# A change to a kernel

A Trainium2 kernel in Tile for eight cores. Each change is traced through the code before it is run; then its result is given, and at the end why.

## The inputs

From the reference program:

~~~python
kernel_name = 'mk_macaron_d1_jaxref_r8_404431'
~~~

The reference program's inputs, by name, type and shape, before any split over the cores:

~~~text
L0_attn_x: bfloat16 [1, 1024, 256]
L0_attn_W_c: bfloat16 [256, 64]
L0_attn_W_cp: bfloat16 [256, 192]
L0_attn_W_qc: bfloat16 [192, 2048]
L0_attn_W_qr: bfloat16 [192, 1024]
L0_attn_W_kc: bfloat16 [64, 2048]
L0_attn_W_kr: bfloat16 [256, 64]
L0_attn_W_v: bfloat16 [64, 2048]
L0_attn_W_o: bfloat16 [2048, 256]
L0_attn_W_idx: bfloat16 [256, 1024]
L0_attn_W_gate: bfloat16 [256, 8]
L0_attn_W_sq: bfloat16 [128, 128]
L0_attn_W_sk: bfloat16 [128, 128]
L0_attn_W_sv: bfloat16 [128, 128]
L0_attn_W_iout: bfloat16 [128, 256]
L0_ffn_gate_w: bfloat16 [8, 256]
L0_ffn_expert_w: bfloat16 [8, 256, 256]
L0_ffn_expert_b: bfloat16 [8, 256]
~~~

## The kernel

This version passes the check below.

~~~python
import numpy as np
import ml_dtypes
import concourse.bass as bass
from concourse import mybir
G = [list(range(8))]
F32, BF, FH = mybir.dt.float32, mybir.dt.bfloat16, mybir.dt.float16
A = mybir.AluOpType
AF = mybir.ActivationFunctionType
AX = mybir.AxisListType
SCALE = 1.0 / np.sqrt(192.0)
NEG = -1.0e30
def input_shard_spec():
    cols = (None, ("core_a", "core_b", "hbm"))
    return {
        "L0_attn_W_qc": cols,
        "L0_attn_W_qr": cols,
        "L0_attn_W_kc": cols,
        "L0_attn_W_v": cols,
        "L0_attn_W_o": (("core_a", "core_b", "hbm"), None),
        "L0_attn_W_idx": cols,
    }
def _as32(a):
    return np.ascontiguousarray(a).view(np.float32)
def _tables():
    inv = 1.0 / 10000.0 ** (np.arange(0, 64, 2).astype(np.float32) / 64)
    fr = np.outer(np.arange(1024, dtype=np.float32), inv)
    cos, sin = np.cos(fr).astype(np.float32), np.sin(fr).astype(np.float32)
    cc = np.concatenate([cos, cos], 1)
    ss = np.concatenate([-sin, sin], 1)
    tab = np.zeros((8, 128, 264), np.float32)
    sel = np.zeros((8, 8, 128), np.float32)
    for r in range(8):
        t = 8 * np.arange(128) + r
        kt = np.zeros((128, 256), np.float16)
        kt[64:, 0:128] = cc[t].T * SCALE
        kt[64:, 128:256] = ss[t].T * SCALE
        tab[r, :, 0:128] = _as32(kt)
        tab[r, :, 128:192] = _as32(np.concatenate([cc[t], ss[t]], 1).astype(np.float16))
        q = 8 * (np.arange(128) % 16) + r
        key = 8 * (np.arange(128) % 16) + np.arange(128) // 16
        mask = np.where(key[None, :] > q[:, None], NEG, 0.0).astype(ml_dtypes.bfloat16)
        tab[r, :, 192:256] = _as32(mask)
        tab[r, :, 256:264] = 128 * np.arange(8)[None, :] + np.arange(128)[:, None]
        sel[r, r, :] = 1.0
    st = np.zeros((128, 128), np.float32)
    st[:, 0:64] = _as32(np.eye(128).astype(ml_dtypes.bfloat16))
    st[:, 64:128] = _as32(np.eye(128).astype(np.float16))
    return tab, sel, st
def kernel(tc, ins, outs):
    nc = tc.nc
    x = ins["L0_attn_x"]
    out = outs[0]
    tab_np, sel_np, st_np = _tables()
    tab_d = nc.inline_tensor(tab_np, name="tabs")
    st_d = nc.inline_tensor(st_np, name="statics")
    sel_d = nc.inline_tensor(sel_np, name="sels")
    with (
        tc.sbuf_pool(name="sb", bufs=1) as sb,
        tc.sbuf_pool(name="wk", bufs=3) as wk,
        tc.psum_pool(name="pa", bufs=1) as pa4,
        tc.psum_pool(name="ps", bufs=2) as ps,
        tc.manual_schedule(),
    ):
        turn = [0]
        def psS():
            turn[0] ^= 1
            k = 1 - turn[0]
            return pa4.tile([128, 1024], F32, name=f"psS{k}", tag=f"S{k}", bufs=1, offset=4096 * k)
        def psY(k, dt=F32):
            return pa4.tile([128, 512 if dt == F32 else 1024], dt, name=f"psY{k}", tag=f"Y{k}", bufs=1, offset=2048 * k)
        def psT(dt=FH):
            return ps.tile([128, 512 if dt == F32 else 1024], dt, name="psT", tag="T", bufs=2)
        def psO(dt=F32):
            return ps.tile([128, 512 if dt == F32 else 1024], dt, name="psO", tag="O", bufs=1)
        def psX(dt=F32):
            return ps.tile([128, 512 if dt == F32 else 1024], dt, name="psX", tag="X", bufs=1)
        nc.scalar.preload_act_table_set("natural_log_exp_and_others")
        we = sb.tile([128, 16, 256], BF, name="we")
        wev = ins["L0_ffn_expert_w"].rearrange("e (h o) d -> o (e h) d", h=2)
        def load_we(eng, j):
            eng.dma_start(out=we[:, 4 * j:4 * j + 4, :], in_=wev[:, 4 * j:4 * j + 4, :])
        xb = sb.tile([128, 256], BF, name="xb")
        xv = x[0].rearrange("(k r) d -> k r d", r=8)
        eb = sb.tile([8, 256], BF, name="eb")
        gw = sb.tile([8, 256], BF, name="gw")
        st = sb.tile([128, 128], F32, name="st")
        load_we(nc.sync, 0)
        nc.scalar.dma_start(out=st[:], in_=st_d[:, :])
        load_we(nc.scalar, 1)
        nc.scalar.dma_start(out=gw[:], in_=ins["L0_ffn_gate_w"][:, :])
        nc.scalar.dma_start(out=eb[:], in_=ins["L0_ffn_expert_b"][:, :])
        pid = nc.sync.partition_id()
        mine = bass.ds(pid, 1)
        nc.sync.dma_start(out=xb[:], in_=xv[:, mine, :].rearrange("k a d -> k (a d)"))
        load_we(nc.sync, 2)
        load_we(nc.sync, 3)
        wqc = sb.tile([96, 2, 2, 128], BF, name="wqc")
        nc.scalar.dma_start(out=wqc[:], in_=ins["L0_attn_W_qc"].rearrange("(c p) (g n) -> p c g n", p=96, g=2))
        wkv = sb.tile([64, 2, 2, 128], BF, name="wkv")
        for j, n in enumerate(("L0_attn_W_kc", "L0_attn_W_v")):
            nc.sync.dma_start(out=wkv[:, j], in_=ins[n].rearrange("p (g n) -> p g n", g=2))
        wqr = sb.tile([96, 2, 2, 64], BF, name="wqr")
        nc.sync.dma_start(out=wqr[:], in_=ins["L0_attn_W_qr"].rearrange("(c p) (g n) -> p c g n", p=96, g=2))
        wo = sb.tile([128, 2, 256], BF, name="wo")
        nc.sync.dma_start(out=wo[:], in_=ins["L0_attn_W_o"].rearrange("(g p) n -> p g n", p=128))
        tab = sb.tile([128, 264], F32, name="tab")
        nc.sync.dma_start(out=tab[:], in_=tab_d[mine].rearrange("a p c -> (a p) c"))
        selm = sb.tile([8, 128], F32, name="selm")
        nc.sync.dma_start(out=selm[:], in_=sel_d[mine].rearrange("a p c -> (a p) c"))
        wz = sb.tile([128, 512], BF, name="wz")
        nc.vector.memset(wz[:], 0.0)
        idb = st[:, 0:64].bitcast(BF)
        idh = st[:, 64:128].bitcast(FH)
        idf = sb.tile([128, 128], F32, name="idf")
        nc.gpsimd.tensor_copy(idf[:], idb)
        wk_in = sb.tile([128, 2, 128], BF, name="wk_in")
        nc.gpsimd.dma_start(out=wk_in[:, :, 0:64], in_=ins["L0_attn_W_c"].rearrange("(c p) n -> p c n", p=128))
        nc.gpsimd.dma_start(out=wk_in[:, :, 64:128], in_=ins["L0_attn_W_kr"].rearrange("(c p) n -> p c n", p=128))
        wcp = sb.tile([128, 2, 192], BF, name="wcp")
        nc.gpsimd.dma_start(out=wcp[:], in_=ins["L0_attn_W_cp"].rearrange("(c p) n -> p c n", p=128))
        wgt = sb.tile([128, 2, 8], BF, name="wgt")
        nc.gpsimd.dma_start(out=wgt[:], in_=ins["L0_attn_W_gate"].rearrange("(c p) n -> p c n", p=128))
        wio = sb.tile([128, 128], BF, name="wio")
        widx = sb.tile([128, 2, 128], BF, name="widx")
        wsss = sb.tile([128, 3, 128], BF, name="wsss")
        def late_loads():
            nc.gpsimd.dma_start(out=wio[:], in_=ins["L0_attn_W_iout"][:, 0:128])
            nc.gpsimd.dma_start(out=widx[:], in_=ins["L0_attn_W_idx"].rearrange("(c p) n -> p c n", p=128))
            for j, n in enumerate(("L0_attn_W_sq", "L0_attn_W_sk", "L0_attn_W_sv")):
                nc.gpsimd.dma_start(out=wsss[:, j, :], in_=ins[n][:, :])
        late_loads()
        tokid = tab[:, 256:264]
        ktab = tab[64:128, 0:128].bitcast(FH)
        qtab = tab[:, 128:192].bitcast(FH)
        qcos, qsin = qtab[:, 0:64], qtab[:, 64:128]
        maskb = tab[:, 192:256].bitcast(BF)
        ones128 = sb.tile([128, 128], BF, name="ones128")
        nc.vector.memset(ones128[:], 1.0)
        onesh = sb.tile([8, 128], FH, name="onesh")
        nc.vector.memset(onesh[:], 1.0)
        epst = sb.tile([128, 1], F32, name="epst")
        nc.vector.memset(epst[:], 1e-5)
        V = sb.tile([128, 8, 65], FH, name="V")
        pw = psO()
        def fill(k, n=512, to=None):
            to = pw[:, 0:n] if to is None else to
            for _ in range(k):
                nc.tensor.matmul(to, lhsT=wz[:, 0:128], rhs=wz[:, 0:to.shape[-1]], start=True, stop=True)
        fill(5)
        fill(1, 256)
        def ln_stats(src, n, act=True):
            stats = sb.tile([128, 6], F32, name=f"stats{n}")
            nc.vector.bn_stats(out=stats[:], in_=src)
            mv = sb.tile([128, 2], F32, name=f"mv{n}")
            nc.vector.bn_aggr(out=mv[:], in_=stats[:])
            rstd = sb.tile([128, 1], F32, name=f"rstd{n}")
            if act:
                ln_act(mv, rstd)
            return mv, rstd
        def ln_act(mv, rstd):
            nc.scalar.activation(out=rstd[:], in_=mv[:, 1:2], func=AF.Ln, bias=epst[:])
            nc.scalar.activation(out=rstd[:], in_=rstd[:], func=AF.Exp, scale=-0.5)
        def ln_apply(dst, src, mv, rstd):
            nc.vector.tensor_scalar(out=dst, in0=src, scalar1=mv[:, 0:1], scalar2=rstd[:],
                                    op0=A.subtract, op1=A.mult)
        def tr2(src, n, dt=FH):
            p = psT(dt)
            for c in range(2):
                nc.tensor.transpose(p[:, c * 128:(c + 1) * 128], src[:, c * 128:(c + 1) * 128],
                                    idh if dt == FH else idb)
            t = sb.tile([128, 2, 128], dt, name=f"tr{n}")
            nc.vector.tensor_copy(t[:].rearrange("p c t -> p (c t)"), p[:, 0:256])
            return t
        def gating(L, r, n):
            m8 = sb.tile([128, 8], F32, name=f"m8{n}")
            nc.vector.max(out=m8[:], in_=L)
            nm = sb.tile([128, 1], F32, name=f"nm{n}")
            nc.vector.tensor_scalar(out=nm[:], in0=m8[:, 0:1], scalar1=r, scalar2=-1.0, op0=A.mult, op1=A.mult)
            E = sb.tile([128, 8], F32, name=f"E{n}")
            nc.scalar.activation(out=E[:], in_=L, func=AF.Exp, bias=nm[:], scale=r)
            def rest():
                wm = sb.tile([128, 8], F32, name=f"wm{n}")
                den = sb.tile([128, 1], F32, name=f"den{n}")
                nc.vector.scalar_tensor_tensor(out=wm[:], in0=L, scalar=m8[:, 1:2], in1=E[:],
                                               op0=A.is_ge, op1=A.mult, accum_out=den[:])
                nc.vector.reciprocal(out=den[:], in_=den[:])
                w = sb.tile([128, 8], F32, name=f"w{n}")
                nc.vector.tensor_scalar(out=w[:], in0=wm[:], scalar1=den[:], scalar2=0.5, op0=A.mult, op1=A.mult)
                return w
            return rest
        class Moe:
            def __init__(self, n):
                self.n = n
                self.ys = {}
                self.t = sb.tile([128, 8, 256], FH, name=f"moet{n}")
                self.acc = None
            def accum(self):
                if self.acc is None:
                    self.acc = psO()
                return self.acc
            def src(self, e):
                if e in self.ys and e >= 4:
                    return self.ys[e][:, 0:256]
                if e < 4 and e not in self.ys:
                    self.ys[e] = psY(e)
                b = e % 4 if 4 not in self.ys else e % 6
                return self.ys[b][:, 256 * (e // 4):256 * (e // 4) + 256]
            def dense(self, es, xT):
                for e in es:
                    for c in range(2):
                        nc.tensor.matmul(self.src(e), lhsT=xT[:, c, :], rhs=weT[:, c, 256 * e:256 * e + 256],
                                         start=(c == 0), stop=(c == 1))
            def wh(self, w):
                self.whs = sb.tile([128, 8], FH, name=f"wh{self.n}")
                nc.vector.tensor_copy(self.whs[:], w[:])
            def whT_mm(self, p=None):
                self.whp = psX(FH) if p is None else p
                nc.tensor.transpose(self.whp[0:8, 0:128], self.whs[:], idh)
            def whT_cp(self):
                self.whTs = sb.tile([8, 128], FH, name=f"whT{self.n}")
                nc.vector.tensor_copy(self.whTs[:], self.whp[0:8, 0:128])
            def whT(self):
                self.whT_mm()
                self.whT_cp()
            def bias(self, start, stop=False):
                nc.tensor.matmul(self.accum()[:, 0:256], lhsT=self.whTs[:], rhs=eb[:], start=start, stop=stop)
            def evac(self, es, w):
                for e in es:
                    if e % 2 == 0:
                        nc.vector.tensor_scalar(out=self.t[:, e, :], in0=self.src(e), scalar1=w[:, e:e + 1],
                                                scalar2=None, op0=A.mult)
                    else:
                        nc.scalar.activation(out=self.t[:, e, :], in_=self.src(e), func=AF.Copy, scale=w[:, e:e + 1])
            def sum(self, es, last=False):
                for e in es:
                    nc.tensor.matmul(self.accum()[:, 0:256], lhsT=idh, rhs=self.t[:, e, :], start=False, stop=last)
        weT = sb.tile([128, 2, 2048], BF, name="weT")
        def tr_we(j, ps2):
            for c in range(2):
                for b in range(4):
                    nc.tensor.transpose(ps2[c][:, b * 128:(b + 1) * 128], we[:, 4 * j + b, c * 128:(c + 1) * 128], idb)
        def cp_we(j, c, ps2):
            if c == 0:
                nc.vector.tensor_copy(weT[:, 0, j * 512:(j + 1) * 512], ps2[0][:, 0:512])
            else:
                nc.scalar.copy(out=weT[:, 1, j * 512:(j + 1) * 512], in_=ps2[1][:, 0:512])
        t0 = (psT(BF), psT(BF))
        tr_we(0, t0)
        cp_we(0, 0, t0)
        cp_we(0, 1, t0)
        gwp = psX(BF)
        for c in range(2):
            nc.tensor.transpose(gwp[:, c * 8:(c + 1) * 8], gw[:, c * 128:(c + 1) * 128], idb[0:8, 0:8])
        gwT = sb.tile([128, 2, 8], BF, name="gwT")
        nc.vector.tensor_copy(gwT[:].rearrange("p c t -> p (c t)"), gwp[:, 0:16])
        mv1, r1 = ln_stats(xb[:], "1")
        xT0 = sb.tile([128, 2, 128], BF, name="xT0")
        px = psO(BF)
        for c in range(2):
            nc.tensor.transpose(px[:, c * 128:(c + 1) * 128], xb[:, c * 128:(c + 1) * 128], idb)
        nc.vector.tensor_copy(xT0[:].rearrange("p c t -> p (c t)"), px[:, 0:256])
        lg = psX()
        for c in range(2):
            nc.tensor.matmul(lg[:, 0:8], lhsT=ones128[:], rhs=gwT[:, c, :], start=(c == 0), stop=(c == 1))
        t1 = (psY(2, BF), psY(3, BF))
        tr_we(1, t1)
        for c in range(2):
            nc.tensor.matmul(lg[:, 8:16], lhsT=xT0[:, c, :], rhs=gwT[:, c, :], start=(c == 0), stop=(c == 1))
        lgs = sb.tile([128, 8], F32, name="lgs")
        nc.vector.tensor_copy(lgs[:], lg[:, 0:8])
        nmu = sb.tile([128, 1], F32, name="nmu")
        nc.vector.tensor_scalar(out=nmu[:], in0=mv1[:, 0:1], scalar1=-1.0, scalar2=None, op0=A.mult)
        L1 = sb.tile([128, 8], F32, name="L1")
        nc.vector.scalar_tensor_tensor(out=L1[:], in0=lgs[:], scalar=nmu[:], in1=lg[:, 8:16],
                                       op0=A.mult, op1=A.add)
        xh1 = sb.tile([128, 256], FH, name="xh1")
        ln_apply(xh1[:], xb[:], mv1, r1)
        cp_we(1, 1, t1)
        px = psO(FH)
        for c in range(2):
            nc.tensor.transpose(px[:, c * 128:(c + 1) * 128], xh1[:, c * 128:(c + 1) * 128], idh)
        gate1 = gating(L1[:], r1[:], "1")
        xT1 = sb.tile([128, 2, 128], FH, name="xT1")
        nc.vector.tensor_copy(xT1[:].rearrange("p c t -> p (c t)"), px[:, 0:256])
        cp_we(1, 0, t1)
        t2 = (psT(BF), psT(BF))
        tr_we(2, t2)
        m1 = Moe("1")
        m1.dense((0, 1), xT1)
        w1 = gate1()
        t3 = (psX(BF), psO(BF))
        tr_we(3, t3)
        cp_we(2, 1, t2)
        cp_we(2, 0, t2)
        m1.dense((2, 3), xT1)
        cp_we(3, 1, t3)
        m1.evac((0, 1), w1)
        cp_we(3, 0, t3)
        p = psT(BF)
        for g in range(2):
            for c in range(2):
                nc.tensor.transpose(p[:, (g * 2 + c) * 96:(g * 2 + c + 1) * 96], wqc[:, c, g, :], idb[0:96, 0:96])
        for g in range(2):
            for j in range(2):
                nc.tensor.transpose(p[:, 384 + (g * 2 + j) * 64:384 + (g * 2 + j + 1) * 64], wkv[:, j, g, :],
                                    idb[0:64, 0:64])
        wT = sb.tile([128, 768], BF, name="wT")
        m1.dense((4, 5), xT1)
        m1.evac((2, 3), w1)
        m1.wh(w1)
        nc.vector.tensor_copy(wT[:, 0:640], p[:, 0:640])
        QWm = sb.tile([96, 2, 2, 128], FH, name="QWm")
        for c in range(2):
            nc.gpsimd.tensor_copy(
                QWm[:, c, :, 64:128].rearrange("p h (two j) -> p h two j", two=2),
                wqr[:, c].rearrange("p h (j two) -> p h two j", two=2))
        nc.tensor.matmul(m1.accum()[:, 0:256], lhsT=idb, rhs=xb[:], start=True, stop=False)
        m1.sum((0, 1))
        m1.dense((6, 7), xT1)
        m1.whT_mm()
        m1.evac((4, 5), w1)
        pq0 = psT(F32)
        for g in range(2):
            for c in range(2):
                nc.tensor.matmul(pq0[0:96, (c * 2 + g) * 64:(c * 2 + g + 1) * 64],
                                 lhsT=wT[:, (g * 2 + c) * 96:(g * 2 + c + 1) * 96],
                                 rhs=wT[:, 384 + g * 128:384 + g * 128 + 64], start=True, stop=True)
        m1.sum((2, 3, 4, 5))
        m1.evac((6, 7), w1)
        m1.whT_cp()
        m1.sum((6, 7))
        m1.bias(False, True)
        x1p = m1.acc[:, 0:256]
        p = psT(BF)
        nc.tensor.transpose(p[:, 0:128], wio[:], idb)
        nc.scalar.copy(out=QWm[:, :, :, 0:64], in_=pq0[0:96, 0:256].rearrange("p (c h n) -> p c h n", c=2, h=2))
        Mm = sb.tile([128, 256], FH, name="Mm")
        Nr = sb.tile([128, 256], FH, name="Nr")
        MA = sb.tile([128, 8, 256], FH, name="MA")
        pm = psY(0)
        pn = psY(1)
        for g in range(2):
            nc.tensor.matmul(pm[64 * g:64 * g + 64, 0:256], lhsT=wT[:, 384 + g * 128 + 64:384 + g * 128 + 128],
                             rhs=wo[:, g, :], start=True, stop=True)
        mv2, r2 = ln_stats(x1p, "2", act=False)
        x1 = sb.tile([128, 256], F32, name="x1")
        nc.scalar.copy(out=x1[:], in_=x1p)
        ln_act(mv2, r2)
        nc.scalar.copy(out=wT[:, 640:768], in_=p[:, 0:128])
        nc.scalar.activation(out=Mm[:], in_=pm[:, 0:256], func=AF.Copy, scale=float(1.0 / SCALE))
        for g in range(2):
            nc.tensor.matmul(pn[:, 0:256], lhsT=wT[:, 640:768], rhs=wo[:, g, :], start=(g == 0), stop=(g == 1))
        fill(3, to=psY(2))
        wkx = sb.tile([128, 2, 192], BF, name="wkx")
        nc.gpsimd.tensor_copy(wkx[:, :, 0:64], wk_in[:, :, 0:64])
        wkr = wk_in[:, :, 64:128].rearrange("p c (j two) -> p c two j", two=2)
        nc.gpsimd.tensor_copy(wkx[:, :, 64:128].rearrange("p c (two j) -> p c two j", two=2), wkr)
        for u in range(2):
            nc.gpsimd.tensor_copy(wkx[:, :, 128 + 32 * u:160 + 32 * u], wkr[:, :, 1 - u, :])
        wg32 = sb.tile([128, 2, 8], F32, name="wg32")
        nc.gpsimd.tensor_copy(wg32[:], wgt[:])
        nc.gpsimd.memset(V[:, :, 64:65], 1.0)
        QW = sb.tile([96, 8, 512], FH, name="QW")
        with tc.collective(replica_groups=G, shared_outs=[QW[:]], sems=1, stream="w") as cc:
            (recv,) = cc.sems
            inc = cc.remote_dma_broadcast_einops(QW[:], QWm[:].rearrange("p c h n -> p (c h n)"),
                                                 remote_sem=recv, repeat="R p f -> S p R f")
            cc.wait_inc(recv, inc, acquire=[QW[:]])
        xh2 = sb.tile([128, 256], FH, name="xh2")
        ln_apply(xh2[:], x1[:], mv2, r2)
        xT2 = tr2(xh2, "x2")
        pk = psX()
        pkr = psT(F32)
        for c in range(2):
            nc.tensor.matmul(pkr[64:128, 0:128], lhsT=wkx[:, c, 64:128], rhs=xT2[:, c, :], start=(c == 0), stop=(c == 1))
        for c in range(2):
            nc.tensor.matmul(pkr[64:128, 128:256], lhsT=wkx[:, c, 128:192], rhs=xT2[:, c, :],
                             start=(c == 0), stop=(c == 1))
        for c in range(2):
            nc.tensor.matmul(pk[0:64, 0:128], lhsT=wkx[:, c, 0:64], rhs=xT2[:, c, :], start=(c == 0), stop=(c == 1))
        pc = psT(F32)
        cpT = sb.tile([96, 2, 128], FH, name="cpT")
        for m in range(2):
            for c in range(2):
                nc.tensor.matmul(pc[0:96, m * 128:(m + 1) * 128], lhsT=wcp[:, c, m * 96:(m + 1) * 96],
                                 rhs=xT2[:, c, :], start=(c == 0), stop=(c == 1))
        kT = sb.tile([128, 128], FH, name="kT")
        kt1 = sb.tile([128, 2, 128], F32, name="kt1")
        nc.scalar.activation(out=kT[0:64, :], in_=pk[0:64, 0:128], func=AF.Copy, scale=float(SCALE))
        nc.vector.tensor_tensor(out=kt1[64:128].rearrange("p a t -> p (a t)"), in0=pkr[64:128, 0:256], in1=ktab,
                                op=A.mult)
        nc.vector.tensor_tensor(out=kT[64:128, :], in0=kt1[64:128, 0, :], in1=kt1[64:128, 1, :], op=A.add)
        nc.scalar.copy(out=Nr[:], in_=pn[:, 0:256])
        nc.scalar.copy(out=cpT[:].rearrange("p c t -> p (c t)"), in_=pc[0:96, 0:256])
        KA = sb.tile([128, 8, 128], FH, name="KA")
        with tc.collective(replica_groups=G, shared_outs=[KA[:]], sems=1, stream="k") as cc:
            (recv,) = cc.sems
            inc = cc.remote_dma_broadcast_einops(KA[:], kT[:], remote_sem=recv, repeat="R p f -> S p R f")
            cc.wait_inc(recv, inc, acquire=[KA[:]])
        with tc.collective(replica_groups=G, shared_outs=[MA[:]], sems=1, stream="m") as cc:
            (recv,) = cc.sems
            inc = cc.remote_dma_broadcast_einops(MA[:], Mm[:], remote_sem=recv, repeat="R p f -> S p R f")
            cc.wait_inc(recv, inc, acquire=[MA[:]])
        xh32 = sb.tile([128, 256], F32, name="xh32")
        xT32 = sb.tile([128, 2, 128], F32, name="xT32")
        gT = sb.tile([8, 128], F32, name="gT")
        GA = sb.tile([8, 8, 128], F32, name="GA")
        XA = sb.tile([128, 8, 256], FH, name="XA")
        gp = {}
        def gates1():
            gp[0] = p = psX(F32)
            for c in range(2):
                nc.tensor.transpose(p[:, c * 128:(c + 1) * 128], xh32[:, c * 128:(c + 1) * 128], idf[:])
        def gates2():
            nc.scalar.copy(out=xT32[:].rearrange("p c t -> p (c t)"), in_=gp[0][:, 0:256])
        def gates3():
            gp[1] = pg = psX()
            for c in range(2):
                nc.tensor.matmul(pg[0:8, 0:128], lhsT=wg32[:, c, :], rhs=xT32[:, c, :], start=(c == 0), stop=(c == 1))
        def gates4():
            nc.scalar.copy(out=gT[:], in_=gp[1][0:8, 0:128])
            with tc.collective(replica_groups=G, shared_outs=[GA[:], XA[:]], sems=1, stream="x") as cc:
                (recv,) = cc.sems
                inc = cc.remote_dma_broadcast_einops(GA[:], gT[:], remote_sem=recv, repeat="R p f -> S p R f")
                inc += cc.remote_dma_broadcast_einops(XA[:], xh2[:], remote_sem=recv, repeat="R p f -> S p R f")
                cc.wait_inc(recv, inc, acquire=[GA[:], XA[:]])
        qT = sb.tile([128, 2, 8, 8, 16], FH, name="qT")
        QWv = QW[:].rearrange("p R (c g f) -> p c g R f", c=2, g=2)
        PQ = {}
        QT = {}
        def q_mm(g, s):
            PQ[g, s] = psY(2 * g + s)
            for c in range(2):
                nc.tensor.matmul(PQ[g, s][:], lhsT=cpT[:, c, :], rhs=QWv[:, c, g, 4 * s:4 * s + 4, :],
                                 start=(c == 0), stop=(c == 1))
        def q_evac(g, s):
            QT[g, s] = qtok = wk.tile([128, 4, 128], FH, name="qtok", bufs=4)
            nc.scalar.copy(out=qtok[:].rearrange("p h n -> p (h n)"), in_=PQ[g, s][:])
        def q_rope(g, s):
            qv = QT[g, s][:, :, 64:128]
            t1 = wk.tile([128, 4, 64], FH, name="qt1")
            t2 = wk.tile([128, 4, 64], FH, name="qt2")
            nc.vector.tensor_tensor(out=t1[:], in0=qv, in1=qcos.unsqueeze(1).to_broadcast([128, 4, 64]), op=A.mult)
            for u in range(2):
                nc.vector.tensor_tensor(
                    out=t2[:, :, 32 * u:32 * u + 32], in0=qv[:, :, 32 * (1 - u):32 * (1 - u) + 32],
                    in1=qsin[:, 32 * u:32 * u + 32].unsqueeze(1).to_broadcast([128, 4, 32]), op=A.mult)
            nc.vector.tensor_tensor(out=qv, in0=t1[:], in1=t2[:], op=A.add)
        def q_tr(g, s):
            QT[g, s, "p"] = pt = psT()
            for h in range(4):
                nc.tensor.transpose(pt[:, h * 128:(h + 1) * 128], QT[g, s][:, h, :], idh)
        def q_cp(g, s, eng):
            src = QT[g, s, "p"][:, 0:512].rearrange("p (h i q) -> p h i q", h=4, i=8)
            dst = qT[:, g, :, 4 * s:4 * s + 4, :].rearrange("p i h q -> p h i q")
            if eng == "v":
                nc.vector.tensor_copy(dst, src)
            else:
                nc.scalar.copy(out=dst, in_=src)
        KR = sb.tile([64, 8, 8, 16], FH, name="KR")
        nc.gpsimd.tensor_copy(KR[:], KA[0:64].rearrange("p R (i k) -> p i R k", k=16))
        def values():
            pv = psX(FH)
            for i in range(8):
                nc.tensor.transpose(pv[:, i * 64:(i + 1) * 64], KR[:, i].rearrange("p R k -> p (R k)"), idh[0:64, 0:64])
            nc.scalar.copy(out=V[:, :, 0:64], in_=pv[:, 0:512].rearrange("p (i d) -> p i d", i=8))
        flat = GA[:].rearrange("p R k -> p (R k)")
        C = {}
        def d0():
            C["t8"] = t8 = sb.tile([8, 8], F32, name="t8")
            nc.vector.max(out=t8[:], in_=flat)
        def d1():
            ti = sb.tile([8, 8], mybir.dt.uint32, name="ti")
            nc.vector.max_index(out=ti[:], in_max=C["t8"][:], in_values=flat)
            C["tf"] = tf = sb.tile([8, 8], F32, name="tf")
            nc.vector.tensor_copy(tf[:], ti[:])
        def p1():
            C["pi"] = pi = psX()
            nc.tensor.matmul(pi[:, 0:8], lhsT=selm[:], rhs=C["tf"][:], start=True, stop=True)
        def d2():
            C["tib"] = tib = sb.tile([128, 8], F32, name="tib")
            nc.vector.tensor_copy(tib[:], C["pi"][:, 0:8])
            C["oh"] = oh = sb.tile([128, 8, 8], FH, name="oh")
            nc.vector.tensor_tensor(out=oh[:], in0=tokid.unsqueeze(2).to_broadcast([128, 8, 8]),
                                    in1=tib[:].unsqueeze(1).to_broadcast([128, 8, 8]), op=A.is_equal)
        def p2():
            C["px"] = px = psX()
            for c in range(2):
                for R in range(8):
                    nc.tensor.matmul(px[:, c * 8:c * 8 + 8], lhsT=XA[:, R, c * 128:(c + 1) * 128],
                                     rhs=C["oh"][:, R, :], start=(R == 0), stop=(R == 7))
        def d3():
            C["xsT"] = xsT = sb.tile([128, 2, 8], FH, name="xsT")
            nc.vector.tensor_copy(xsT[:].rearrange("p c k -> p (c k)"), C["px"][:, 0:16])
        def p3():
            C["p2"] = p2 = psX()
            for c in range(2):
                nc.tensor.matmul(p2[:, 0:8], lhsT=widx[:, c, :], rhs=C["xsT"][:, c, :], start=(c == 0), stop=(c == 1))
        def d4():
            C["selT"] = selT = sb.tile([128, 8], FH, name="selT")
            nc.vector.tensor_copy(selT[:], C["p2"][:, 0:8])
        def p4():
            C["p3"] = p3 = psX()
            for j in range(2):
                nc.tensor.matmul(p3[:, 8 * j:8 * j + 8], lhsT=wsss[:, j, :], rhs=C["selT"][:], start=True, stop=True)
            nc.tensor.matmul(p3[0:8, 128:256], lhsT=C["selT"][:], rhs=wsss[:, 2, :], start=True, stop=True)
        def d5():
            C["sqk"] = sqk = sb.tile([128, 16], FH, name="sqk")
            nc.vector.tensor_copy(sqk[:], C["p3"][:, 0:16])
            C["sv"] = sv = sb.tile([8, 128], FH, name="sv")
            nc.vector.tensor_copy(sv[:], C["p3"][0:8, 128:256])
        def p5():
            C["p4"] = p4 = psX()
            nc.tensor.matmul(p4[0:8, 0:8], lhsT=C["sqk"][:, 0:8], rhs=C["sqk"][:, 8:16], start=True, stop=True)
        def d6():
            isd = float(1.0 / np.sqrt(128.0))
            smx = sb.tile([8, 1], F32, name="smx")
            nc.vector.tensor_reduce(out=smx[:], in_=C["p4"][0:8, 0:8], axis=AX.X, op=A.max, negate=True)
            nc.vector.tensor_scalar(out=smx[:], in0=smx[:], scalar1=isd, scalar2=None, op0=A.mult)
            C["sP"] = sP = sb.tile([8, 8], FH, name="sP")
            C["sl"] = sl = sb.tile([8, 1], F32, name="sl")
            nc.scalar.activation(out=sP[:], in_=C["p4"][0:8, 0:8], func=AF.Exp, bias=smx[:], scale=isd,
                                 accum_out=sl[:])
        def d7():
            sl = C["sl"]
            nc.vector.reciprocal(out=sl[:], in_=sl[:])
            C["slb"] = slb = sb.tile([8, 1], FH, name="slb")
            nc.vector.tensor_scalar(out=slb[:], in0=sl[:], scalar1=0.125, scalar2=None, op0=A.mult)
        def p7():
            C["p5"] = p5 = psX()
            nc.tensor.matmul(p5[0:8, 0:1], lhsT=C["sP"][:], rhs=C["slb"][:], start=True, stop=True)
        def d8():
            C["su"] = su = sb.tile([8, 1], FH, name="su")
            nc.vector.tensor_copy(su[:], C["p5"][0:8, 0:1])
        def p8():
            C["p6"] = p6 = psX()
            nc.tensor.matmul(p6[:, 0:1], lhsT=C["sv"][:], rhs=C["su"][:], start=True, stop=True)
        def d9():
            C["sbT"] = sbT = sb.tile([128, 1], FH, name="sbT")
            nc.vector.tensor_copy(sbT[:], C["p6"][:, 0:1])
        def p9():
            C["p7"] = p7 = psX()
            nc.tensor.matmul(p7[0:1, 0:256], lhsT=C["sbT"][:], rhs=Nr[:], start=True, stop=True)
        CA = sb.tile([8, 256], FH, name="CA")
        def d10():
            cR = sb.tile([1, 256], FH, name="cR")
            nc.scalar.copy(out=cR[:], in_=C["p7"][0:1, 0:256])
            with tc.collective(replica_groups=G, shared_outs=[CA[:]], sems=1, stream="c") as cc:
                (recv,) = cc.sems
                inc = cc.remote_dma_broadcast_einops(CA[:], cR[:], remote_sem=recv, repeat="R p f -> S (R p) f")
                cc.wait_inc(recv, inc, acquire=[CA[:]])
        DS = [d0, d1, d2, d3, d4, d5, d6, d7, d8, d9, d10]
        PS = [None, p1, p2, p3, p4, p5, None, p7, p8, p9, None]
        KAv = KA[:].rearrange("p R (i k) -> p i R k", k=16)
        OT = sb.tile([128, 8, 8, 16], FH, name="OT")
        PO = psO()
        units = [(7, (0,)), (6, (0,)), (7, (1,)), (6, (1,)), (5, (0,)), (5, (1,)), (4, (0,)), (4, (1,)),
                 (3, (0, 1)), (2, (0, 1)), (1, (0, 1)), (0, (0, 1))]
        S, P, NM, PTP, PTS = {}, {}, {}, {}, {}
        def st_qk(u):
            i, gs = units[u]
            S[u] = s = psS()
            nb = (i + 4) // 4
            for g in gs:
                o = 512 * g if len(gs) == 2 else 0
                lq = qT[:, g, i].rearrange("p h q -> p (h q)")
                for b in range(nb):
                    hi = min(4 * b + 4, i + 1)
                    nc.tensor.matmul(s[:, o + 512 * b:o + 128 * hi], lhsT=lq, rhs=KAv[:, 4 * b:hi],
                                     start=True, stop=(b != nb - 1))
                nc.tensor.matmul(s[:, o + 128 * i:o + 128 * i + 128], lhsT=idb, rhs=maskb, start=False, stop=True)
        def st_max(u):
            i, gs = units[u]
            nk = 128 * (i + 1)
            NM[u] = nm = wk.tile([128, 2], F32, name="nmx")
            if len(gs) == 2:
                nc.vector.tensor_reduce(out=nm[:], in_=S[u][:].rearrange("p (g k) -> p g k", g=2)[:, :, 0:nk],
                                        axis=AX.X, op=A.max, negate=True)
            else:
                nc.vector.tensor_reduce(out=nm[:, 0:1], in_=S[u][:, 0:nk], axis=AX.X, op=A.max, negate=True)
        def st_exp(u):
            i, gs = units[u]
            nk = 128 * (i + 1)
            P[u] = pp = wk.tile([128, 1024], FH, name="P")
            for n, g in enumerate(gs):
                o = 512 * n
                nc.scalar.activation(out=pp[:, o:o + nk], in_=S[u][:, o:o + nk], func=AF.Exp, bias=NM[u][:, n:n + 1])
        def st_tr(u):
            i, gs = units[u]
            nk = 128 * (i + 1)
            PTP[u] = pt = psT()
            for n in range(len(gs)):
                for j in range(i + 1):
                    nc.tensor.transpose(pt[:, n * nk + j * 128:n * nk + (j + 1) * 128],
                                        P[u][:, 512 * n + j * 128:512 * n + (j + 1) * 128], idh)
        def st_pt(u):
            i, gs = units[u]
            w = 128 * (i + 1) * len(gs)
            PTS[u] = PT = wk.tile([128, 1024], FH, name="PT")
            if u in (9, 10, 11):
                nc.vector.tensor_copy(PT[:, 0:w], PTP[u][:, 0:w])
            else:
                nc.scalar.copy(out=PT[:, 0:w], in_=PTP[u][:, 0:w])
        def st_pv(u):
            i, gs = units[u]
            nk = 128 * (i + 1)
            po = PO[:, 256 * (i % 2):256 * (i % 2) + 256]
            for n, g in enumerate(gs):
                for j in range(i + 1):
                    nc.tensor.matmul(po[:, 128 * g:128 * g + 65], lhsT=PTS[u][:, n * nk + j * 128:n * nk + (j + 1) * 128],
                                     rhs=V[:, j, :], start=(j == 0), stop=(j == i))
        OS = {}
        NRM = {3: 6, 7: 4, 9: 2, 11: 0}
        def norm(u):
            if u not in NRM:
                return
            pov = PO[:].rearrange("p (a d) -> p a d", a=4)
            rl = wk.tile([128, 4], F32, name="rl")
            nc.vector.reciprocal(out=rl[:], in_=pov[:, :, 64])
            OS[u] = osb = wk.tile([128, 4, 64], FH, name="osb")
            nc.vector.tensor_tensor(out=osb[:], in0=pov[:, :, 0:64],
                                    in1=rl[:].unsqueeze(2).to_broadcast([128, 4, 64]), op=A.mult)
        def norm2(u):
            if u not in NRM:
                return
            pot = psT()
            for a in range(2):
                nc.tensor.transpose(pot[:, 128 * a:128 * a + 128],
                                    OS[u][:, 2 * a:2 * a + 2, :].rearrange("p g d -> p (g d)"), idh)
            i0 = NRM[u]
            nc.scalar.copy(out=OT[:, :, i0:i0 + 2, :],
                           in_=pot[:, 0:256].rearrange("p (i h q) -> p h i q", i=2, h=8))
        SCHED = {(1, 0): 0, (2, 0): 1, (3, 0): 2, (4, 0): 3, (4, 1): 4, (5, 0): 5, (5, 1): 6,
                 (6, 1): 7, (7, 0): 8, (7, 1): 9, (8, 0): 10}
        def dve_part(u, slot):
            k = SCHED.get((u, slot))
            if k is not None:
                DS[k]()
        def pe_part(u, slot):
            k = SCHED.get((u, slot))
            if k is not None and PS[k]:
                PS[k]()
        n = len(units)
        fill(2, to=psY(1))
        q_mm(0, 0)
        q_evac(0, 0)
        q_mm(0, 1)
        q_evac(0, 1)
        ln_apply(xh32[:], x1[:], mv2, r2)
        gates1()
        q_mm(1, 0)
        gates2()
        q_rope(0, 0)
        q_evac(1, 0)
        q_tr(0, 0)
        q_mm(1, 1)
        q_cp(0, 0, "s")
        q_rope(0, 1)
        q_evac(1, 1)
        q_tr(0, 1)
        gates3()
        q_cp(0, 1, "v")
        st_qk(0)
        gates4()
        q_rope(1, 0)
        q_tr(1, 0)
        st_qk(1)
        st_max(0)
        x1h = sb.tile([128, 2, 256], BF, name="x1h")
        nc.gpsimd.tensor_copy(x1h[:, 0, :], x1[:])
        nc.gpsimd.tensor_tensor(out=x1h[:, 1, :], in0=x1[:], in1=x1h[:, 0, :], op=A.subtract)
        st_exp(0)
        q_cp(1, 0, "s")
        q_rope(1, 1)
        st_max(1)
        q_tr(1, 1)
        values()
        q_cp(1, 1, "s")
        for u in range(n):
            if u + 1 < n:
                st_exp(u + 1)
            if u + 2 < n:
                st_qk(u + 2)
            pe_part(u - 1, 1)
            st_tr(u)
            if u >= 2:
                norm(u - 2)
            dve_part(u, 0)
            if u + 2 < n:
                st_max(u + 2)
            if u >= 1:
                st_pv(u - 1)
            pe_part(u, 0)
            st_pt(u)
            dve_part(u, 1)
            if u >= 2:
                norm2(u - 2)
        st_pv(n - 1)
        pout = psX()
        for k in range(2):
            nc.tensor.matmul(pout[:, 0:256], lhsT=idb, rhs=x1h[:, k, :], start=(k == 0), stop=False)
        nc.tensor.matmul(pout[:, 0:256], lhsT=onesh[:], rhs=CA[:], start=False, stop=False)
        norm(n - 2)
        norm2(n - 2)
        norm(n - 1)
        norm2(n - 1)
        for R in range(8):
            nc.tensor.matmul(pout[:, 0:256], lhsT=OT[:, R].rearrange("p i q -> p (i q)"), rhs=MA[:, R, :],
                             start=False, stop=(R == 7))
        x2p = pout[:, 0:256]
        fill(3, to=psY(0))
        mv3, r3 = ln_stats(x2p, "3", act=False)
        x2 = sb.tile([128, 256], F32, name="x2")
        nc.scalar.copy(out=x2[:], in_=x2p)
        ln_act(mv3, r3)
        xh3 = sb.tile([128, 256], FH, name="xh3")
        ln_apply(xh3[:], x2[:], mv3, r3)
        xT3 = tr2(xh3, "x3")
        lg2 = psT(F32)
        for c in range(2):
            nc.tensor.matmul(lg2[:, 0:8], lhsT=xT3[:, c, :], rhs=gwT[:, c, :], start=(c == 0), stop=(c == 1))
        m2 = Moe("2")
        m2.ys[4] = psT(F32)
        m2.dense((0, 1, 2, 3, 4), xT3)
        nm3 = sb.tile([128, 1], F32, name="nm3")
        nc.vector.tensor_reduce(out=nm3[:], in_=lg2[:, 0:8], axis=AX.X, op=A.max, negate=True)
        m83 = sb.tile([128, 8], F32, name="m83")
        nc.vector.max(out=m83[:], in_=lg2[:, 0:8])
        E3 = sb.tile([128, 8], F32, name="E3")
        nc.scalar.activation(out=E3[:], in_=lg2[:, 0:8], func=AF.Exp, bias=nm3[:])
        w2 = sb.tile([128, 8], F32, name="w2")
        den2 = sb.tile([128, 1], F32, name="den2")
        nc.vector.scalar_tensor_tensor(out=w2[:], in0=lg2[:, 0:8], scalar=m83[:, 1:2], in1=E3[:],
                                       op0=A.is_ge, op1=A.mult, accum_out=den2[:])
        m2.ys[5] = psX()
        m2.dense((5,), xT3)
        m2.evac((0, 1), w2)
        m2.wh(w2)
        m2.evac((2, 3), w2)
        m2.dense((6, 7), xT3)
        m2.whT_mm(psT(FH))
        m2.whT_cp()
        m2.evac((4, 5), w2)
        m2.bias(True)
        m2.sum((0, 1, 2, 3))
        m2.evac((6, 7), w2)
        m2.sum((4, 5))
        nc.vector.reciprocal(out=den2[:], in_=den2[:])
        rd2 = sb.tile([128, 1], F32, name="rd2")
        nc.vector.tensor_scalar(out=rd2[:], in0=den2[:], scalar1=0.5, scalar2=None, op0=A.mult)
        m2.sum((6,))
        m2.sum((7,), True)
        yo = sb.tile([128, 256], BF, name="yo")
        nc.vector.scalar_tensor_tensor(out=yo[:], in0=m2.acc[:, 0:256], scalar=rd2[:], in1=x2[:],
                                       op0=A.mult, op1=A.add)
        ov = out[0].rearrange("(k r) d -> k r d", r=8)
        YA = sb.tile([128, 8, 256], BF, name="YA")
        halves = [slice(0, 64), slice(64, 128)]
        with tc.collective(replica_groups=G, shared_outs=[YA[h] for h in halves], sems=2, stream="y") as cc:
            incs = [cc.remote_dma_broadcast_einops(YA[h], yo[h], remote_sem=sem, repeat="R p f -> S p R f")
                    for h, sem in zip(halves, cc.sems)]
            for h, sem, inc in zip(halves, cc.sems, incs):
                cc.wait_inc(sem, inc, acquire=[YA[h]])
        for h, eng in zip(halves, (nc.sync, nc.scalar)):
            eng.dma_start(out=ov[h], in_=YA[h])
~~~

## The check

Each version is built for the chip and then run in the instruction-level simulator with its race detector on. The run must end, and the outputs must be finite and agree with the reference within bounds. A version can fail by a data race, a semaphore race, a deadlock, NaN or inf, wrong values, a read of memory that it has not written, or a refusal by the build. The simulator fills memory that was never written with NaN and refuses most reads of bytes that still belong to an earlier tile. Tile gives a tile its slot at its first write; tiles of one tag take their slots in the order in which the code first writes them, while other ready work may be reordered; a deadlock over slots is found when the kernel is built.

## Change 1, to the kernel above

~~~diff
--- before.py
+++ after.py
@@ -338,7 +338,7 @@
         Nr = sb.tile([128, 256], FH, name="Nr")
         MA = sb.tile([128, 8, 256], FH, name="MA")
         pm = psY(0)
-        pn = psY(1)
+        pn = psY(3)
         for g in range(2):
             nc.tensor.matmul(pm[64 * g:64 * g + 64, 0:256], lhsT=wT[:, 384 + g * 128 + 64:384 + g * 128 + 128],
                              rhs=wo[:, g, :], start=True, stop=True)
@@ -348,9 +348,7 @@
         ln_act(mv2, r2)
         nc.scalar.copy(out=wT[:, 640:768], in_=p[:, 0:128])
         nc.scalar.activation(out=Mm[:], in_=pm[:, 0:256], func=AF.Copy, scale=float(1.0 / SCALE))
-        for g in range(2):
-            nc.tensor.matmul(pn[:, 0:256], lhsT=wT[:, 640:768], rhs=wo[:, g, :], start=(g == 0), stop=(g == 1))
-        fill(3, to=psY(2))
+        fill(4, to=psY(2))
         wkx = sb.tile([128, 2, 192], BF, name="wkx")
         nc.gpsimd.tensor_copy(wkx[:, :, 0:64], wk_in[:, :, 0:64])
         wkr = wk_in[:, :, 64:128].rearrange("p c (j two) -> p c two j", two=2)
@@ -384,13 +382,14 @@
             for c in range(2):
                 nc.tensor.matmul(pc[0:96, m * 128:(m + 1) * 128], lhsT=wcp[:, c, m * 96:(m + 1) * 96],
                                  rhs=xT2[:, c, :], start=(c == 0), stop=(c == 1))
+        for g in range(2):
+            nc.tensor.matmul(pn[:, 0:256], lhsT=wT[:, 640:768], rhs=wo[:, g, :], start=(g == 0), stop=(g == 1))
         kT = sb.tile([128, 128], FH, name="kT")
         kt1 = sb.tile([128, 2, 128], F32, name="kt1")
         nc.scalar.activation(out=kT[0:64, :], in_=pk[0:64, 0:128], func=AF.Copy, scale=float(SCALE))
         nc.vector.tensor_tensor(out=kt1[64:128].rearrange("p a t -> p (a t)"), in0=pkr[64:128, 0:256], in1=ktab,
                                 op=A.mult)
         nc.vector.tensor_tensor(out=kT[64:128, :], in0=kt1[64:128, 0, :], in1=kt1[64:128, 1, :], op=A.add)
-        nc.scalar.copy(out=Nr[:], in_=pn[:, 0:256])
         nc.scalar.copy(out=cpT[:].rearrange("p c t -> p (c t)"), in_=pc[0:96, 0:256])
         KA = sb.tile([128, 8, 128], FH, name="KA")
         with tc.collective(replica_groups=G, shared_outs=[KA[:]], sems=1, stream="k") as cc:
@@ -554,15 +553,18 @@
         KAv = KA[:].rearrange("p R (i k) -> p i R k", k=16)
         OT = sb.tile([128, 8, 8, 16], FH, name="OT")
         PO = psO()
-        units = [(7, (0,)), (6, (0,)), (7, (1,)), (6, (1,)), (5, (0,)), (5, (1,)), (4, (0,)), (4, (1,)),
-                 (3, (0, 1)), (2, (0, 1)), (1, (0, 1)), (0, (0, 1))]
+        units = [[(7, 0, 0)], [(6, 0, 0)], [(5, 0, 0)], [(7, 1, 0)], [(6, 1, 0)], [(5, 1, 0)], [(4, 0, 0)], [(4, 1, 0)],
+                 [(2, 0, 0), (2, 1, 512), (0, 0, 384), (0, 1, 896)], [(3, 0, 0), (3, 1, 512)], [(1, 0, 0), (1, 1, 512)]]
+        slot = {}
+        for grp in ((5, 6, 7), (0, 2, 4), (1, 3)):
+            for k, i in enumerate(grp):
+                slot[i] = 144 * k
+        NRM = {5: (5, 1, 3), 8: (0, 2, 3), 10: (1, 2, 2)}
         S, P, NM, PTP, PTS = {}, {}, {}, {}, {}
         def st_qk(u):
-            i, gs = units[u]
             S[u] = s = psS()
-            nb = (i + 4) // 4
-            for g in gs:
-                o = 512 * g if len(gs) == 2 else 0
+            for i, g, o in units[u]:
+                nb = (i + 4) // 4
                 lq = qT[:, g, i].rearrange("p h q -> p (h q)")
                 for b in range(nb):
                     hi = min(4 * b + 4, i + 1)
@@ -570,66 +572,64 @@
                                      start=True, stop=(b != nb - 1))
                 nc.tensor.matmul(s[:, o + 128 * i:o + 128 * i + 128], lhsT=idb, rhs=maskb, start=False, stop=True)
         def st_max(u):
-            i, gs = units[u]
-            nk = 128 * (i + 1)
-            NM[u] = nm = wk.tile([128, 2], F32, name="nmx")
-            if len(gs) == 2:
-                nc.vector.tensor_reduce(out=nm[:], in_=S[u][:].rearrange("p (g k) -> p g k", g=2)[:, :, 0:nk],
+            NM[u] = nm = wk.tile([128, 4], F32, name="nmx")
+            bl = units[u]
+            if len(bl) == 1:
+                nc.vector.tensor_reduce(out=nm[:, 0:1], in_=S[u][:, 0:128 * bl[0][0] + 128], axis=AX.X, op=A.max,
+                                        negate=True)
+            for k in range(0, len(bl) if len(bl) > 1 else 0, 2):
+                i, g, o = bl[k]
+                nc.vector.tensor_reduce(out=nm[:, k:k + 2],
+                                        in_=S[u][:].rearrange("p (g k) -> p g k", g=2)[:, :, o:o + 128 * (i + 1)],
                                         axis=AX.X, op=A.max, negate=True)
-            else:
-                nc.vector.tensor_reduce(out=nm[:, 0:1], in_=S[u][:, 0:nk], axis=AX.X, op=A.max, negate=True)
         def st_exp(u):
-            i, gs = units[u]
-            nk = 128 * (i + 1)
             P[u] = pp = wk.tile([128, 1024], FH, name="P")
-            for n, g in enumerate(gs):
-                o = 512 * n
-                nc.scalar.activation(out=pp[:, o:o + nk], in_=S[u][:, o:o + nk], func=AF.Exp, bias=NM[u][:, n:n + 1])
+            for k, (i, g, o) in enumerate(units[u]):
+                w = 128 * (i + 1)
+                nc.scalar.activation(out=pp[:, o:o + w], in_=S[u][:, o:o + w], func=AF.Exp, bias=NM[u][:, k:k + 1])
         def st_tr(u):
-            i, gs = units[u]
-            nk = 128 * (i + 1)
             PTP[u] = pt = psT()
-            for n in range(len(gs)):
+            n = 0
+            for i, g, o in units[u]:
                 for j in range(i + 1):
-                    nc.tensor.transpose(pt[:, n * nk + j * 128:n * nk + (j + 1) * 128],
-                                        P[u][:, 512 * n + j * 128:512 * n + (j + 1) * 128], idh)
+                    nc.tensor.transpose(pt[:, n:n + 128], P[u][:, o + j * 128:o + (j + 1) * 128], idh)
+                    n += 128
         def st_pt(u):
-            i, gs = units[u]
-            w = 128 * (i + 1) * len(gs)
+            w = sum(128 * (i + 1) for i, g, o in units[u])
             PTS[u] = PT = wk.tile([128, 1024], FH, name="PT")
-            if u in (9, 10, 11):
+            if u in (9, 10):
                 nc.vector.tensor_copy(PT[:, 0:w], PTP[u][:, 0:w])
             else:
                 nc.scalar.copy(out=PT[:, 0:w], in_=PTP[u][:, 0:w])
         def st_pv(u):
-            i, gs = units[u]
-            nk = 128 * (i + 1)
-            po = PO[:, 256 * (i % 2):256 * (i % 2) + 256]
-            for n, g in enumerate(gs):
+            n = 0
+            for i, g, o in units[u]:
+                c = slot[i] + 72 * g
                 for j in range(i + 1):
-                    nc.tensor.matmul(po[:, 128 * g:128 * g + 65], lhsT=PTS[u][:, n * nk + j * 128:n * nk + (j + 1) * 128],
-                                     rhs=V[:, j, :], start=(j == 0), stop=(j == i))
+                    nc.tensor.matmul(PO[:, c:c + 65], lhsT=PTS[u][:, n:n + 128], rhs=V[:, j, :],
+                                     start=(j == 0), stop=(j == i))
+                    n += 128
         OS = {}
-        NRM = {3: 6, 7: 4, 9: 2, 11: 0}
         def norm(u):
             if u not in NRM:
                 return
-            pov = PO[:].rearrange("p (a d) -> p a d", a=4)
-            rl = wk.tile([128, 4], F32, name="rl")
-            nc.vector.reciprocal(out=rl[:], in_=pov[:, :, 64])
-            OS[u] = osb = wk.tile([128, 4, 64], FH, name="osb")
-            nc.vector.tensor_tensor(out=osb[:], in0=pov[:, :, 0:64],
-                                    in1=rl[:].unsqueeze(2).to_broadcast([128, 4, 64]), op=A.mult)
+            m = 2 * NRM[u][2]
+            pov = PO[:, 0:72 * m].rearrange("p (a d) -> p a d", a=m)
+            rl = wk.tile([128, 6], F32, name="rl")
+            nc.vector.reciprocal(out=rl[:, 0:m], in_=pov[:, :, 64])
+            OS[u] = osb = wk.tile([128, 6, 64], FH, name="osb")
+            nc.vector.tensor_tensor(out=osb[:, 0:m], in0=pov[:, :, 0:64],
+                                    in1=rl[:, 0:m].unsqueeze(2).to_broadcast([128, m, 64]), op=A.mult)
         def norm2(u):
             if u not in NRM:
                 return
+            i0, step, m = NRM[u]
             pot = psT()
-            for a in range(2):
+            for a in range(m):
                 nc.tensor.transpose(pot[:, 128 * a:128 * a + 128],
                                     OS[u][:, 2 * a:2 * a + 2, :].rearrange("p g d -> p (g d)"), idh)
-            i0 = NRM[u]
-            nc.scalar.copy(out=OT[:, :, i0:i0 + 2, :],
-                           in_=pot[:, 0:256].rearrange("p (i h q) -> p h i q", i=2, h=8))
+            nc.scalar.copy(out=OT[:, :, i0:i0 + step * (m - 1) + 1:step, :],
+                           in_=pot[:, 0:128 * m].rearrange("p (i h q) -> p h i q", i=m, h=8))
         SCHED = {(1, 0): 0, (2, 0): 1, (3, 0): 2, (4, 0): 3, (4, 1): 4, (5, 0): 5, (5, 1): 6,
                  (6, 1): 7, (7, 0): 8, (7, 1): 9, (8, 0): 10}
         def dve_part(u, slot):
@@ -658,9 +658,9 @@
         q_rope(0, 1)
         q_evac(1, 1)
         q_tr(0, 1)
-        gates3()
         q_cp(0, 1, "v")
         st_qk(0)
+        gates3()
         gates4()
         q_rope(1, 0)
         q_tr(1, 0)
@@ -671,14 +671,16 @@
         nc.gpsimd.tensor_tensor(out=x1h[:, 1, :], in0=x1[:], in1=x1h[:, 0, :], op=A.subtract)
         st_exp(0)
         q_cp(1, 0, "s")
+        st_max(1)
         q_rope(1, 1)
-        st_max(1)
+        values()
         q_tr(1, 1)
-        values()
-        q_cp(1, 1, "s")
         for u in range(n):
             if u + 1 < n:
                 st_exp(u + 1)
+            if u == 0:
+                q_cp(1, 1, "s")
+                nc.scalar.copy(out=Nr[:], in_=pn[:, 0:256])
             if u + 2 < n:
                 st_qk(u + 2)
             pe_part(u - 1, 1)
@@ -700,8 +702,6 @@
         for k in range(2):
             nc.tensor.matmul(pout[:, 0:256], lhsT=idb, rhs=x1h[:, k, :], start=(k == 0), stop=False)
         nc.tensor.matmul(pout[:, 0:256], lhsT=onesh[:], rhs=CA[:], start=False, stop=False)
-        norm(n - 2)
-        norm2(n - 2)
         norm(n - 1)
         norm2(n - 1)
         for R in range(8):
@@ -739,12 +739,11 @@
         m2.evac((2, 3), w2)
         m2.dense((6, 7), xT3)
         m2.whT_mm(psT(FH))
+        m2.evac((4, 5), w2)
         m2.whT_cp()
-        m2.evac((4, 5), w2)
         m2.bias(True)
-        m2.sum((0, 1, 2, 3))
+        m2.sum((0, 1, 2, 3, 4, 5))
         m2.evac((6, 7), w2)
-        m2.sum((4, 5))
         nc.vector.reciprocal(out=den2[:], in_=den2[:])
         rd2 = sb.tile([128, 1], F32, name="rd2")
         nc.vector.tensor_scalar(out=rd2[:], in0=den2[:], scalar1=0.5, scalar2=None, op0=A.mult)
~~~

### Trace

1. Hunks in order.
   - `pn = psY(1)` becomes `pn = psY(3)`: tag Y3, one slot, byte 6144, the fourth bank of `pa4`.
   - The two `pn` matmuls leave their place before the fill, and the fill goes from 3 to 4 into `psY(2)`. The matmuls return after the `pc` matmuls.
   - The ACT copy of `pn` into `Nr` leaves the kT/cpT group.
   - `units` becomes 11 lists of `(i, g, o)`. `slot` and a new `NRM` place results in `PO` at 72-column pitch. `st_*`, `norm` and `norm2` are rewritten.
   - `gates3()` goes after `st_qk(0)`. `st_max(1)` goes before `q_rope(1, 1)`, and `values()` before `q_tr(1, 1)`.
   - `q_cp(1, 1, "s")` and the `Nr` copy go into trip `u == 0`, after `st_exp(1)`.
   - `norm(n - 2)` and `norm2(n - 2)` are dropped.
   - In `m2`, `whT_cp` follows `evac((4, 5))`, and the sums of 4 and 5 precede `evac((6, 7))`.

2. Bank map. `psS` gives S0 at byte 0 and S1 at 4096, each 4096 bytes long. `psY(k)` sits at 2048k and is 2048 bytes long. Y3 is therefore 6144 to 8191, the upper half of S1. Every one of these tags has `bufs=1`.

3. Is Y3 free when `pn` is first written? Earlier users are `t1[1]`, read by `cp_we(1, 1, t1)`, and `m1.ys[3]`, holding experts 3 and 7. Expert 7 is read by `m1.evac((6, 7), w1)`, before the `pn` matmuls. The slot is free. The operands `wT[:, 640:768]` and `wo` are written well before the new position, by `nc.scalar.copy(out=wT[:, 640:768], ...)` and the early load. The first write of `pn` succeeds.

4. Who takes Y3 next? `PQ[g, s] = psY(2 * g + s)`:
   - (0, 0) gives Y0, (0, 1) gives Y1 and (1, 0) gives Y2.
   - (1, 1) gives Y3.
   - `q_mm(1, 1)` is written in the prologue, before the unit loop, and its first matmul is the first write of a new Y3 tile. It needs the slot that `pn` holds.

   A tile is released only after all its accessors, and the last accessor of `pn` is now `nc.scalar.copy(out=Nr[:], in_=pn[:, 0:256])`, inside `if u == 0`.

5. Can that copy run before `q_mm(1, 1)`? The ACT order as written is `q_evac(0,0)`, `q_evac(0,1)`, `gates2`, `q_evac(1,0)`, `q_cp(0,0,"s")`, `q_evac(1,1)`, the `gates4` copy, `st_exp(0)`, `q_cp(1,0,"s")`, `st_exp(1)`, `q_cp(1,1,"s")`, `Nr`. `q_evac(1, 1)` reads `PQ[1, 1]`, which `q_mm(1, 1)` fills. The kernel runs under `tc.manual_schedule()`, so this order is taken as the issue order. The Trainium skill's PSUM page states that the ScalarE queue is strict FIFO, so a blocked `q_evac(1, 1)` holds back everything behind it.

   The cycle is: PE `q_mm(1, 1)` waits for the release of `pn`; the release waits for the ACT copy to `Nr`; that copy stands behind ACT `q_evac(1, 1)`; and that waits for PE `q_mm(1, 1)`.

6. Could some overlap closure save it? `st_qk(1)` calls `psS` a second time. `turn` goes 0 to 1 (S0) for unit 0, then 1 to 0 (S1) for unit 1. S1 covers Y3's bytes too and is written before `u == 0`. So even apart from tag Y3, unit 1's scores need bytes that `pn` still occupies. `st_exp(1)`, ahead of the `Nr` copy on ACT, reads those scores. This is a second cycle through the same tile, and no line between the `pn` matmuls and trip 0 reads `pn`.

7. Would a scheduler free to hoist ready work escape? The `Nr` copy depends only on the `pn` matmuls, so hoisting it above `q_evac(1, 1)` would break both cycles. `tc.manual_schedule()` speaks against that, though its implementation is not printed. This is the remaining doubt.

8. Attention indices.
   - Unit 8 puts (2,0) at 0 to 383, (0,0) at 384 to 511, (2,1) at 512 to 895 and (0,1) at 896 to 1023. These are disjoint and fill S0 or S1 exactly.
   - `st_max` reads `[:, :, 0:384]` into columns 0 and 1 of `nm`, and `[:, :, 384:512]` into 2 and 3. This matches list order.
   - Transposes pack 384 + 384 + 128 + 128 = 1024 columns, the size of a `psT` tile in FH. `st_pv` walks the same `n`.
   - Unit 9 packs 512 + 512, and unit 10 packs 256 + 256.

9. `PO` columns: slots are 0, 144 and 288, plus 72 for g = 1, so the last result ends at 288 + 72 + 65 = 425, inside 512. `pov` spans 432, and only columns 0 to 64 of each 72 are read, all written by `PO[:, c:c + 65]`. Each `start=True` clears bits across the bank, as the PSUM page warns, but each (i, g) group finishes before the next begins, so no open sum is lost.

10. Is `PO` reused too early? Units 0 to 5 fill i = 7, 6, 5. `norm(5)` runs in trip 7 before `st_pv(6)`, the first write of the next set. `norm(8)` runs in trip 10 before `st_pv(9)`. After the loop, `st_pv(10)` precedes `norm(10)`. `OT` indices are 5:8, 0:5:2 and 1:4:2, which together cover 0 to 7. The dropped `norm(9)` has no entry in `NRM`.

11. Group g = 1 first appears in unit 3, whose `st_qk(3)` is in trip 1, after `q_cp(1, 1)` in trip 0. For tag X, `gates1`, `gates3` and `values` still alternate with their reads. On tag T, `q_tr(1, 1)` is drained in trip 0 before `st_tr(0)`, and two slots suffice.

12. The `m2` hunk: `sum` over 4 and 5 follows `evac((4, 5), w2)`, and `bias(True)` follows `whT_cp`. The accumulation order still opens with the bias and closes with expert 7.

13. Weighing: the rewritten attention and the final MoE hold up in steps 8 to 12. The deciding place is `pn` in Y3, live from the k/c projections to trip 0, across `q_mm(1, 1)` (same tag, one slot) and `st_qk(1)` (same bytes). In the written order the wait closes on itself on every schedule that keeps it. The build is expected to report a deadlock over slots before any value is computed.

Verdict before the run: it deadlocks (chance of passing: 7 in 100).

### Result

The version deadlocked.

~~~text
concourse.bass_interp.DeadlockException: Deadlock detected!
Tile psY3_456 (needed by I-457, InstMatmult from kernel.py::433) is waiting for a slot of tag 'Y3' of pool 'pa' (bufs=1); all of that tag's slots are held by psY3_338.
If the tiles on a line above must be live at the same time, raise bufs= for their tag or give some of them another tag.
If tiles on the same bytes must be live at the same time, give one of them other bytes, for example with offset= or a larger ring window.
Core 0, ins I-458, InstMatmult from kernel.py::433 deadlocked waiting for instruction I-457, InstMatmult from kernel.py::433 to start in instruction I-458
Core 0, ins I-467, InstTensorCopy from kernel.py::437 deadlocked waiting for instruction I-458, InstMatmult from kernel.py::433 to complete in instruction I-467
Core 0, ins I-469, InstMatmult from kernel.py::451 deadlocked waiting for instruction I-458, InstMatmult from kernel.py::433 to start in instruction I-469
Core 0, ins I-470, InstMatmult from kernel.py::451 deadlocked waiting for instruction I-469, InstMatmult from kernel.py::451 to start in instruction I-470
Core 0, ins I-471, InstMatmult from kernel.py::451 deadlocked waiting for instruction I-469, InstMatmult from kernel.py::451 to start in instruction I-471
Core 0, ins I-473, InstTensorCopy from kernel.py::456 deadlocked waiting for instruction I-471, InstMatmult from kernels/t
~~~

## Trying a fix

Steps 4 and 5 found it: psY3_456, needed by I-457, is the Y3 tile of `q_mm(1, 1)`, and the holder psY3_338 is `pn`. Step 6's byte overlap also counts. The repair needs a bank unused until trip 0 ends; tag O is idle until `st_pv(0)`.

~~~diff
--- before.py
+++ after.py
@@ -339,5 +339,5 @@
         MA = sb.tile([128, 8, 256], FH, name="MA")
         pm = psY(0)
-        pn = psY(3)
+        pn = psO()
         for g in range(2):
             nc.tensor.matmul(pm[64 * g:64 * g + 64, 0:256], lhsT=wT[:, 384 + g * 128 + 64:384 + g * 128 + 128],
~~~

The sum in `m1.acc` is read into `x1` and the statistics before the `pn` matmuls, and `PO` is first written in trip 1, after the `Nr` copy of trip 0. Both cycles through bytes 6144 to 8191 vanish, with the late matmuls and copy kept. No PSUM is added. The risk left is a fault in the rewritten attention or the reordered prologue that the deadlock hid; steps 8 to 12 give reasons against one. Chance of passing: 88 in 100.

The patched version passed the check.

The run confirms that `pn` in tag O removes the deadlock and that no second fault shows in the check; the patched version was not run on a chip. The patch cures the fault and keeps the late matmuls and the `Nr` copy in trip 0. It gives up the change's choice of `psY(3)`, and `st_pv(0)` now waits for the `Nr` copy. Issuing that copy before `q_mm(1, 1)` is another place to mend.

## Why change 1 failed

The rule is the message's own: a tag with one buffer gives its slot to a new tile only when the old one lets go. If the reader that frees it stands on ACT behind work that needs the new tile, the written order that `tc.manual_schedule()` keeps on ACT closes the circle.

In the first kernel `pn` sat in Y1 and its copy stood beside the `cpT` copy, before `q_mm(0, 1)`.

On a chip. The build stops while the instructions are being ordered, so no program exists and nothing reaches a chip.

The trace in hindsight. Steps 4 and 5 decided it. Step 5's "The ACT order as written is" leaves out the V copy of `values()`, which falls between `q_cp(1,0,"s")` and `st_exp(1)`; the cycle is unaffected. Step 9's "`pov` spans 432" holds for units 5 and 8; unit 10 has m = 4, so 288. The failing run settles step 7's doubt, which rested on the unprinted `tc.manual_schedule()`: the copy was not hoisted. Step 6's second cycle, over S1's bytes, does not appear in the printed message and was not run separately; the patched version lacks it, since `pn` has left those bytes.

To carry over. When a change moves the last read of a PSUM tile to a later point, list every new tile of the same tag, and every tile on the same bytes, that is first written in between. With one slot, the read must not wait for that write, neither through its data nor through earlier work in its engine's order. Issuing the read before the write is one way to ensure this; giving the tile a bank that nothing else takes in between is another.
